# A change to a kernel

A Trainium2 kernel in raw Bass. Each change is traced through the code before it is run; then its result is given, and at the end why.

## The inputs

From the reference program:

~~~python
kernel_name = 'mk_vit_tower_d1_tok_img256_r4_ccaee5'
~~~

The reference program's inputs, by name, type and shape:

~~~text
x: float32 [4, 64, 56, 56]
L0_tok_w1: float32 [192, 64]
L0_tok_b1: float32 [192]
L0_tok_w2: float32 [64, 64]
L0_tok_b2: float32 [64]
L0_tok_pos_emb: float32 [7, 7]
L0_attn_Wq: float32 [64, 64]
L0_attn_Wk: float32 [64, 64]
L0_attn_Wv: float32 [64, 64]
L0_ffn_Wr: float32 [64, 8]
L0_ffn_br: float32 [8]
L0_ffn_W1: float32 [8, 64, 128]
L0_ffn_b1: float32 [8, 128]
L0_ffn_W2: float32 [8, 128, 64]
L0_ffn_b2: float32 [8, 64]
L0_ffn_gamma: float32 [64]
L0_ffn_beta: float32 [64]
~~~

## The kernel

This version passes the check below. Parts that the changes do not touch are left out, as marked.

~~~python
import math
import numpy as np
import concourse.bass as bass
from concourse import mybir
from contextlib import ExitStack
F32 = mybir.dt.float32
F16 = mybir.dt.float16
BF16 = mybir.dt.bfloat16
I32 = mybir.dt.int32
LOW = F16
ALU = mybir.AluOpType
ACT = mybir.ActivationFunctionType
AX = mybir.AxisListType
B, C, HT = 4, 64, 56
WS, NH = 4, 8
WT = WS * WS
NTOK = HT * HT
NW = HT // WS
NPAIR = NW * NW // 2
TILES = -(-NTOK // 128)
UT = 5
UPB = TILES // UT
UNITS = B * UPB
UP = UT * 4
UC = UP * WT
UTOK = UT * 128
HF = UTOK // 2
NE, NF = 8, 128
EPS = 1e-5
RW = HT + 2
RAWW = 6 + HT * RW + 2
KC = 448
NKC = NTOK // KC
CAPACITY = float(math.ceil(B * NTOK * 1.25 / NE))
HEAD_ROWS = 20
C_ID, C_REP, C_HEAD, C_PAR, C_WIN, C_EDGE = 0, 128, 384, 392, 408, 410
C_RANK = C_EDGE + TILES * WT
C_DIAG = C_RANK + NE
C_END = C_DIAG + B
# ... lines 40 to 67 left out
W_END = 722
def vit_tower(nc, x, wts, Wq, Wk, Wv, Wr, br, W1, b1_t, W2, fb2, gamma, beta, cst, out, tok):
    ctx = ExitStack()
    with ctx:
        def sb(name, shape, dt=F32):
            return ctx.enter_context(nc.sbuf_tensor(name, shape, dt))
        def sem(name):
            return ctx.enter_context(nc.semaphore(name))
        bank = [ctx.enter_context(nc.psum_tensor(f"bank{i}", [128, 512], F32)) for i in range(8)]
# ... lines 77 to 81 left out
        cs = sb("cs", [128, C_END])
# ... lines 83 to 96 left out
        def cut(n, dt=F32):
            words = n if dt in (F32, I32) else -(-n // 2)
            a = scr[:, at[0]:at[0] + words]
            at[0] += words
            assert at[0] <= 22300, at[0]
            return a if dt == F32 else a.bitcast(dt)
# ... lines 103 to 121 left out
        GROUP = 5
        NP = 2 * GROUP
        CLOSE = TILES + GROUP + 2
        TAIL = 2
        LEAD = 34
        JOBS = 3
# ... lines 128 to 157 left out
        b2s = cut(B * C).rearrange("p (b c) -> p b c", c=C)
        wq2, wk2, wv2 = (sb(n, [64, 128]) for n in ("wq2", "wk2", "wv2"))
        an = sb("an", [128, 128])
        a3 = sb("a3", [128, 3, 128], BF16)
        wvx = sb("wvx", [128, 66])
        sc = sb("sc", [128, 4])
        wr = sb("wr", [64, NE])
        brr = sb("brr", [B, NE])
        gar, ber = (sb(n, [128, C]) for n in ("gar", "ber"))
        ones = sb("ones", [128, 128])
        S = {n: sem(n) for n in (
            "consts_loaded",
            "win_weights_loaded",
            "glob_weights_loaded",
            "expert_weights_loaded",
            "band_ordered",
# ... lines 174 to 204 left out
            "tokens_transposed",
            "tokens_t_copied",
            "window_phase_done",
            "glob_weights_centred",
            "glob_products_ready",
            "product_max_ready",
            "product_part_ready",
            "job_computed",
            "job_used",
# ... lines 214 to 245 left out
        class Chain:
            def __init__(self, eng, name):
                self.eng, self.sem, self.n = eng, S[name], 0
            def __call__(self, ins, lag=0, meanwhile=None):
                self.n += 1
                ins.then_inc(self.sem, 1)
                if meanwhile:
                    meanwhile()
                if self.n > lag:
                    self.eng.wait_ge(self.sem, self.n - lag)
        def halves(ap):
            return ap.rearrange("p (n q) -> p n q", q=WT)
        def bc(ap, shape):
            return ap.to_broadcast(shape)
        def tk(ap, c=C):
            return ap.rearrange("p (t c) -> p t c", c=c)
        def unit_tiles(u):
            return slice(u * UT, u * UT + UT)
# ... lines 264 to 286 left out
        def band_rows(u):
            s_ = u % UPB
            return list(range(8 * UT * s_ // NW, min(NW, 8 * UT * (s_ + 1) // NW)))
        def band(b, a_):
            return (out[b].rearrange("(a i b j) c -> a b i (j c)", a=NW, i=WS, b=NW)[a_],
                    tok[b].rearrange("(n i j) c -> n i (j c)", i=WS, j=WS)[a_ * NW:(a_ + 1) * NW])
        def job_bank(idx):
            return bank[5 + idx % JOBS]
        SIDES = ((0, 2), (1, 3, 4))
        SIDE_AT = (0, 256)
        def hidden_at(i):
            side = next(z for z in range(2) if i in SIDES[z])
            return SIDE_AT[side] + 128 * SIDES[side].index(i)
        def chosen(n):
            return bank[7 if n == 1 else 1]
        @block.sync
        def _(sp):
            def load_x(b):
                head = HEAD_ROWS if b == 0 else 0
                image = []
                for hf in range(2):
                    off = 4 * (1 - hf)
                    image.append(raw[b % 2][64 * hf:64 * hf + 64, off:off + HT * RW].rearrange("p (r c) -> p r c", c=RW))
                    if head:
                        sp.dma_start(image[hf][:, 0:head, 0:HT], x[b, :, 2:2 + head, :]).then_inc(S["image_head_loaded"], 16)
                for hf, im in enumerate(image):
                    sp.dma_start(im[:, head:HT - 2, 0:HT], x[b, :, 2 + head:HT, :]).then_inc(S[f"image_loaded{b % 2}"], 16)
                    sp.dma_start(im[:, HT - 2:HT, 0:HT], x[b, :, 0:2, :]).then_inc(S[f"image_loaded{b % 2}"], 16)
            sp.dma_start(wt[:, :], wts).then_inc(S["win_weights_loaded"], 16)
            load_x(0)
            load_x(1)
            for d, s in ((wq2, Wq), (wk2, Wk), (wv2, Wv)):
                for hf in range(2):
                    sp.dma_start(d[:, 64 * hf:64 * hf + 64], s).then_inc(S["glob_weights_loaded"], 16)
            sp.dma_start(wr[:, :], Wr).then_inc(S["glob_weights_loaded"], 16)
            sp.dma_start(brr[:, :], br.to_broadcast([B, NE])).then_inc(S["glob_weights_loaded"], 16)
            sp.dma_start(gar[:, :], gamma.to_broadcast([128, C])).then_inc(S["glob_weights_loaded"], 16)
            sp.dma_start(ber[:, :], beta.to_broadcast([128, C])).then_inc(S["glob_weights_loaded"], 16)
            for b in range(2, B):
                sp.wait_ge(S["band_ordered"], NW * (b - 1))
# ... lines 327 to 333 left out
            def bands(u):
                sp.wait_ge(S[f"tokens_out{u % 2}"], 16 * (u // 2 + 1))
                for a_ in band_rows(u)[0::2 if u == UNITS - 1 else 1]:
                    dst, src = band(u // UPB, a_)
                    sp.dma_start(dst, src).then_inc(S["out_stored"], 16)
# ... lines 339 to 346 left out
        NW1 = 16
        NW2 = 16 * (6 + 4)
        @block.gpsimd
        def _(g):
# ... lines 351 to 362 left out
            def wrap(b, r0=0, r1=HT):
                if r1 < HT:
                    g.wait_ge(S["image_head_loaded"], 32)
                else:
                    g.wait_ge(S[f"image_loaded{b % 2}"], 64 * (b // 2 + 1))
                rows = raw[b % 2][64:128, 0:HT * RW].rearrange("p (r c) -> p r c", c=RW)
                ch(g.tensor_copy(rows[:, r0:r1, HT:HT + 2], rows[:, r0:r1, 0:2]))
            def order(b, wi):
                band = raw[b % 2][:, 6 + wi * WS * RW:6 + (wi + 1) * WS * RW].rearrange("p (i c) -> p i c", c=RW)
                src = band[:, :, 0:56].rearrange("p i (m q) -> p m i q", q=8)[:, :, :, 0:4]
                at0 = b * UPB * UC + wi * (NW // 2) * WT
                dst = xw[:, at0:at0 + (NW // 2) * WT].rearrange("p (m i q) -> p m i q", i=WS, q=WS)
                g.tensor_copy(dst, src).then_inc(S["band_ordered"], 1)
                g.wait_ge(S["band_ordered"], NW * b + wi + 1)
            def v_mask(u):
                g.wait_ge(S["repeated_copied"], u + 1)
                if u >= 2:
                    g.wait_ge(S["win_out_ready"], u - 1)
                for q in range(2):
                    r = slice(32 * q, 32 * q + 32)
                    g.tensor_tensor(vb[u % 2][r, :, 16 * q:16 * q + 16], rs[r, :].rearrange("p (n c) -> p n c", c=16),
                                    bc(cs[r, C_PAR:C_PAR + 16].rearrange("p (o c) -> p o c", o=1), [32, 48, 16]), ALU.mult).then_inc(S["values_placed_pool"], 1)
                    g.wait_ge(S["values_placed_pool"], 2 * u + q + 1)
            def s_shift(u):
                g.wait_ge(S["scores_max_ready"], 2 * u + 2)
                s = s1.rearrange("p (n k) -> p n k", k=WT)
                g.tensor_tensor(s, s, bc(mx.rearrange("p (n o) -> p n o", o=1), [128, UT * NH, WT]), ALU.subtract).then_inc(S["scores_shifted"], 1)
                g.wait_ge(S["scores_shifted"], u + 1)
            def p_norm(u):
                g.wait_ge(S["win_exp_ready"], 2 * u + 2)
                g.tensor_tensor(pn.rearrange("p (n k) -> p n k", k=WT), pn.rearrange("p (n k) -> p n k", k=WT),
                                bc(rden.rearrange("p (n o) -> p n o", o=1), [128, UT * NH, WT]), ALU.mult).then_inc(S["win_probs_ready"], 1)
                g.wait_ge(S["win_probs_ready"], u + 1)
            def root(n, stats):
                var, y = (stats[:, k * UT:(k + 1) * UT] for k in (3, 4))
                g.wait_ge(S["variance_ready"], n + 1)
                g.tensor_tensor(y, var, nhalf[:, :], ALU.pow).then_inc(S["root_ready"], 1)
            wrap(0, 0, HEAD_ROWS)
            for wi in range(NW):
                if wi == HEAD_ROWS // WS - 1:
                    wrap(0, HEAD_ROWS)
                order(0, wi)
                if wi == 5:
                    g.wait_ge(S["win_weights_loaded"], NW1)
                    g.tensor_tensor(bias[:, :, :], cs[:, C_EDGE:C_EDGE + TILES * WT].rearrange("p (t k) -> p t k", k=WT),
                                    bc(posq.rearrange("p (o k) -> p o k", o=1), [128, TILES, WT]), ALU.add).then_inc(S["setup_done"], 1)
                    g.wait_ge(S["setup_done"], 2)
            for u in range(UNITS + 3):
                if 1 <= u <= UNITS:
                    s_shift(u - 1)
                if u >= 3:
                    root(u - 3, ln_s[:, :])
                if 1 <= u <= UNITS:
                    p_norm(u - 1)
                if u < UNITS:
                    v_mask(u)
                    b, s_ = u // UPB + 1, u % UPB
                    if b < B:
                        if s_ == 0:
                            wrap(b)
                        for wi in range(3 * s_, min(NW, 3 * s_ + 3)):
                            order(b, wi)
            g.wait_ge(S["product_max_ready"], 1)
            g.partition_all_reduce(sc[:, 1:2], sc[:, 0:1], 128, bass.bass_isa.ReduceOp.max).then_inc(S["product_max_ready"], 1)
            def add_beta(i):
                g.wait_ge(S["expert_input_ready"], i + 1)
                hu = h[:, unit_tiles(i), :]
                ch(g.tensor_tensor(hu, hu, bc(ber[:, :].rearrange("p (o c) -> p o c", o=1), [128, UT, C]), ALU.add))
            g.wait_ge(S["glob_weights_loaded"], NW2)
            for i in range(UNITS - 2):
                root(UNITS + i, ln_s[:, :])
                add_beta(i)
            root(2 * UNITS - 2, ln_s[:, :])
            add_beta(UNITS - 2)
            root(2 * UNITS - 1, ln_s[:, :])
            add_beta(UNITS - 1)
            def out_rest(u):
                g.wait_ge(S["out_normed"], u + 1)
                y3 = tk(y2[u % 2])
                ch(g.tensor_tensor(y3, y3, bc(gar[:, :].rearrange("p (o c) -> p o c", o=1), [128, UT, C]), ALU.mult))
                if u >= 2:
                    g.wait_ge(S[f"tokens_out{u % 2}"], 16 * (u // 2))
                g.tensor_tensor(yo[u % 2], y3, h[:, unit_tiles(u), :], ALU.add).then_inc(S["out_ready"], 1)
                g.wait_ge(S["out_ready"], u + 1)
            def add_second_bias(u):
                g.wait_ge(S["expert_input_transposed"], u + 1)
                g.wait_ge(S["second_weights_ready"], 2 * (u // UPB) + 2)
                x3u = x3[:, unit_tiles(u), :]
                g.tensor_tensor(x3u, x3u, bc(b2s[:, u // UPB, :].rearrange("p (o c) -> p o c", o=1), [128, UT, C]), ALU.add).then_inc(S["residual_biased"], 1)
            add_second_bias(0)
            add_second_bias(1)
# ... lines 454 to 461 left out
        def _(a):
            ch = Chain(a, "scalar_chain")
            a.dma_start(cs[:, :], cst).then_inc(S["consts_loaded"], 16)
            a.wait_ge(S["win_weights_loaded"], NW1)
            a.wait_ge(S["consts_loaded"], 16)
            ch(a.activation(bqs[:, :], bqc, ACT.Copy, scale=float(1 / math.sqrt(C / NH))))
            def x_copy(u):
                b, s_ = u // UPB, u % UPB
                a.wait_ge(S["band_ordered"], NW * b + min(NW, -(-UP * (s_ + 1) // (NW // 2))))
                if u >= 2:
                    a.wait_ge(S["qkv_ready"], u - 1)
                a.activation(xu[u % 2][:, 0:UC], xw[:, u * UC:(u + 1) * UC], ACT.Copy).then_inc(S["x_copied"], 1)
            a.wait_ge(S["buffers_zeroed"], 1)
            x_copy(0)
            for u in range(UNITS + 4):
# ... lines 477 to 515 left out
                if u < UNITS:
# ... lines 517 to 519 left out
                    for q in range(2, 4):
                        r = slice(32 * q, 32 * q + 32)
                        for par in range(2):
                            c0 = 16 * q + 8 * par
                            a.activation(vb[u % 2][r, :, c0:c0 + 8], rs[r, :].rearrange("p (n c) -> p n c", c=16)[:, :, 8 * par:8 * par + 8], ACT.Copy,
                                         scale=cs[r, C_WIN + par:C_WIN + par + 1]).then_inc(S["values_placed_act"], 1)
                if 0 <= g < UNITS:
                    a.wait_ge(S["tokens_transposed"], g + 1)
                    a.activation(xt[:, g * UTOK:(g + 1) * UTOK], bank[2][:, :].bitcast(F16)[:, 0:UTOK], ACT.Copy).then_inc(S["tokens_t_copied"], 1)
                if u + 1 < UNITS:
                    x_copy(u + 1)
            a.wait_ge(S["product_part_ready"], 3)
            a.wait_ge(S["window_phase_done"], 1)
            def q_high(i, hf, idx):
                if i >= 3 and hf == 0:
                    a.wait_ge(S["energies_ready"], 2 * TILES * (i - 2))
                a.wait_ge(S["job_computed"], idx + 1)
                a.activation(qh[i % 3][:, HF * hf:HF * hf + HF], job_bank(idx)[:, 0:HF], ACT.Copy).then_inc(S["query_high"], 1)
            def unnorm(i):
                a.wait_ge(S["step_added"], (i + 1) * TILES)
                if i >= 1:
                    a.wait_ge(S["job_computed"], finish_job[i - 1] + 1)
                for hf in range(2):
                    r = slice(64 * hf, 64 * hf + 64)
                    a.activation(un[r, HF * hf:HF * hf + HF], bank[4][r, 0:HF], ACT.Copy).then_inc(S["sums_copied"], 1)
            for g in range(-LEAD, UNITS * TILES):
# ... lines 546 to 548 left out
                if g >= 0:
# ... lines 550 to 553 left out
                    for hf in range(2):
                        a.wait_ge(S["energies_ready"], 2 * g + hf + 1)
                        a.activation(p32[g % NP][:, HF * hf:HF * hf + HF], bank[(2 * g + hf) % 4][:, 0:HF], ACT.Exp, scale=sc[:, 1:2]).then_inc(S["exp_ready"], 1)
            unnorm(UNITS - 1)
            def pick_expert(n, e0, e1):
                for e in range(e0, e1):
                    m = n * NE + e
                    if m >= 2 * NE:
                        a.wait_ge(S["expert_added"], m - NE + 1)
                    a.activation(pick[e], ident, ACT.Copy, scale=cf[:, m:m + 1]).then_inc(S["diagonal_ready"], 1)
# ... lines 564 to 594 left out
        def _(t):
# ... lines 596 to 599 left out
            for u in range(UNITS + 4):
                e, f, d, g = u - 1, u - 2, u - 3, u - 4
                if 0 <= e < UNITS:
# ... lines 603 to 606 left out
                    for p in range(UP):
                        tt, q = p // 4, p % 4
                        l = t.matmul(bank[5 + tt // 4][32 * q:32 * q + 32, tt % 4 * 128:tt % 4 * 128 + 128],
                                     qb[e % 2][:, p, :], km[:, p, :, :], start=True, stop=True)
                    l.then_inc(S["win_scores_ready"], 1)
                if 0 <= d < UNITS:
# ... lines 613 to 620 left out
                    t.wait_ge(S["repeated_copied"], min(f + 2, UNITS))
                    for i in range(UT):
                        l = t.transpose(bank[3 + i // 4][:, i % 4 * 128:i % 4 * 128 + 128], pn[:, i * 128:i * 128 + 128], ident)
                    l.then_inc(S["probs_transposed"], 1)
                if u < UNITS:
                    t.wait_ge(S["x_copied"], u + 1)
                    if u >= 1:
                        t.wait_ge(S["queries_placed"], 2 * u)
                        t.wait_ge(S["keys_biased"], u)
                        t.wait_ge(S["values_biased"], u)
                    if u >= 3:
                        t.wait_ge(S["win_out_picked"], u - 2)
                    if u >= 5:
                        t.wait_ge(S["tokens_t_copied"], u - 4)
                    t.matmul(bank[0][:, 0:UC], wqb, xw[:, u * UC:(u + 1) * UC], start=True, stop=True)
                    t.matmul(bank[1][:, 0:UC], wkb, xw[:, u * UC:(u + 1) * UC], start=True, stop=True)
                    for j in range(3):
                        l = t.matmul(bank[2][:, 128 * j:128 * j + 128], xu[u % 2][:, 128 * j:128 * j + 128], wvb, start=True, stop=True)
                    l.then_inc(S["qkv_ready"], 1)
                if 0 <= d < UNITS:
                    t.wait_ge(S["win_out_t_copied"], d + 1)
                    for j in range(3):
                        l = t.matmul(bank[7][:, 128 * j:128 * j + 128], ots[:, 128 * j:128 * j + 128], w2b, start=True, stop=True)
                    l.then_inc(S["projection_ready"], 1)
                if u < UNITS:
                    t.wait_ge(S["values_biased"], u + 1)
                    if f >= 0:
                        t.wait_ge(S["probs_t_copied"], 2 * f + 2)
                    if u >= 1:
                        t.wait_ge(S["repeated_copied"], u)
                    for j in range(8):
                        for q in range(4):
                            l = t.matmul(bank[3 + j // 4][32 * q:32 * q + 32, j % 4 * 96:j % 4 * 96 + 96], cs[:, C_REP + 32 * j:C_REP + 32 * j + 32],
                                         v2.rearrange("p (n c) -> p n c", c=C)[:, :, 16 * q:16 * q + 16], start=True, stop=True)
                    l.then_inc(S["values_repeated"], 1)
                if 0 <= g < UNITS:
                    t.wait_ge(S["tokens_normed"], g + 1)
                    t.wait_ge(S["values_biased"], min(u + 1, UNITS))
                    if g >= 1:
                        t.wait_ge(S["tokens_t_copied"], g)
                    for i in range(UT):
                        l = t.transpose(bank[2][:, :].bitcast(F16)[:, i * 128:i * 128 + 128], xnu[:, i, :], id16[:, :])
                    l.then_inc(S["tokens_transposed"], 1)
                if 0 <= f < UNITS:
                    t.wait_ge(S["probs_t_copied"], 2 * f + 2)
                    t.wait_ge(S["values_placed_pool"], 2 * f + 2)
                    t.wait_ge(S["values_placed_act"], 4 * f + 4)
                    if u < UNITS:
                        t.wait_ge(S["queries_placed"], 2 * u + 2)
                        t.wait_ge(S["keys_biased"], u + 1)
                    if f >= 1:
                        t.wait_ge(S["win_out_picked"], f)
                    for p in range(UP):
                        tt, q = p // 4, p % 4
                        w0 = (3 * (p % 8) + p // 8) * 2
                        l = t.matmul(bank[tt // 4][32 * q:32 * q + 32, tt % 4 * 128:tt % 4 * 128 + 128],
                                     pts[:, tt * 128 + 32 * q:tt * 128 + 32 * q + 32], vb[f % 2][:, w0:w0 + 2, :], start=True, stop=True)
                    l.then_inc(S["win_out_ready"], 1)
            t.wait_ge(S["glob_weights_centred"], 3)
            t.wait_ge(S["tokens_t_copied"], UNITS)
            t.matmul(bank[2][:, 0:128], wq2[:, :], wk2[:, :], start=True, stop=True).then_inc(S["glob_products_ready"], 1)
            t.transpose(bank[3][:, 0:64], wv2[:, :], cs[0:64, C_ID:C_ID + 64]).then_inc(S["glob_products_ready"], 1)
            t.wait_ge(S["product_part_ready"], 3)
            t.wait_ge(S["window_phase_done"], 1)
            t.wait_ge(S["tokens_t_copied"], UNITS)
            def xslot(idx):
                if idx >= JOBS:
                    t.wait_ge(S["job_used"], idx - JOBS + 1)
                return job_bank(idx)
            def q_proj(i, hf, idx):
                bk_ = xslot(idx)
                c0 = i * UTOK + hf * HF
                for j in range(3):
                    l = t.matmul(bk_[:, 0:HF], a3[:, j, :], xt[:, c0:c0 + HF], start=j == 0, stop=j == 2)
                l.then_inc(S["job_computed"], 1)
            def q_max(i, n, idx):
                tt, kc = n // NKC, n % NKC
                bk_ = xslot(idx)
                c0 = i // UPB * TILES * 128 + kc * KC
                if n == 0:
                    t.wait_ge(S["query_high"], 2 * i + 2)
                t.matmul(bk_[:, 0:KC], qh[i % 3][:, tt * 128:tt * 128 + 128], xt[:, c0:c0 + KC], start=True, stop=True).then_inc(S["job_computed"], 1)
            def max_rows(i, hf, idx):
                t.wait_ge(S["maxima_ready"], i + 1)
                bk_ = xslot(idx)
                for c0 in (0, 128, 256):
                    lo = hf * HF + c0
                    n = min(128, HF - c0)
                    while n > 0:
                        tt, p0 = lo // 128, lo % 128
                        m = min(n, 128 - p0)
                        l = t.matmul(bk_[0:64, lo - hf * HF:lo - hf * HF + m], zm[:, tt, :], id16[:, p0:p0 + m], start=True, stop=True)
                        lo += m
                        n -= m
                l.then_inc(S["job_computed"], 1)
            def finish(i, _, idx):
                t.wait_ge(S["sums_copied"], 2 * i + 2)
                bk_ = xslot(idx)
                for j in range(UT):
                    l = t.matmul(bk_[:, 66 * j:66 * j + 66], un[:, 128 * j:128 * j + 128], wvx[:, :], start=True, stop=True)
                l.then_inc(S["job_computed"], 1)
            def energies(i, k):
                s = i * TILES + k
                if k == 0:
                    t.wait_ge(S["job_used"], shift_job[i] + 2)
                kt = i // UPB * TILES + k
                for hf in range(2):
                    n = 2 * s + hf
                    if n >= 4:
                        t.wait_ge(S["exp_ready"], n - 3)
                    for j, q in enumerate((qh, ql)):
                        l = t.matmul(bank[n % 4][:, 0:HF], xt[:, kt * 128:kt * 128 + 128], q[i % 3][:, HF * hf:HF * hf + HF], start=j == 0, stop=j == 1)
                    l.then_inc(S["energies_ready"], 1)
            def values(s):
                i, k = s // TILES, s % TILES
                kt = i // UPB * TILES + k
                if k == 0 and i >= 1:
                    t.wait_ge(S["sums_copied"], 2 * i)
                t.wait_ge(S["exp_ready"], 2 * s + 2)
                for hf in range(2):
                    l = t.matmul(bank[4][64 * hf:64 * hf + 64, 0:HF], xv[:, kt, :], p32[s % NP][:, HF * hf:HF * hf + HF], start=k == 0, stop=k == TILES - 1)
                l.then_inc(S["step_added"], 1)
# ... lines 743 to 752 left out
            def keep_warm(bk_, n):
                for _ in range(n):
                    t.matmul(bk_[:, 0:HF], xt[:, 0:128], xt[:, 0:HF], start=True, stop=True)
            t.wait_ge(S["exp_ready"], 2 * UNITS * TILES)
            t.wait_ge(S["expert_input_ready"], UNITS - 1)
            for b in range(B - 1):
                t.matmul(bank[4][0:64, 384 + b:385 + b], acc3[:, b, :], ones[:, 0:1], start=True, stop=True)
            for i in range(TILES):
                if i == TILES - UT:
# ... lines 762 to 765 left out
            t.wait_ge(S["router_step_vector"], 1)
            t.matmul(bank[6][0:B, 16:16 + NE], acc3t[0:64, :], wr[:, :], start=True, stop=True).then_inc(S["router_step_tensor"], 1)
            keep_warm(bank[2], 8)
            t.wait_ge(S["router_step_vector"], 2)
            t.matmul(bank[6][0:B, 32:32 + NE], ones[0:B, 0:B], rt[0:B, 0:NE], start=True, stop=True).then_inc(S["router_step_tensor"], 1)
            keep_warm(bank[2], 36)
            t.wait_ge(S["router_step_vector"], 3)
            t.matmul(bank[6][:, 64:64 + 4 * B * NE], ones[0:B, :], cf[0:B, :], start=True, stop=True).then_inc(S["router_step_tensor"], 1)
            def select(n, e0, e1):
                if n >= 2 and e0 == 0:
                    t.wait_ge(S["second_weights_ready"], n)
                for e in range(e0, e1):
                    if n == 1:
                        t.wait_ge(S["diagonal_ready_vector"], e + 1)
                    else:
                        t.wait_ge(S["diagonal_ready"], (n * NE if n == 0 else (n - 1) * NE) + e + 1)
                    t.matmul(chosen(n)[:, 0:NF + 2 * C], (pick1 if n == 1 else pick)[e], wd[:, e, :], start=e == 0, stop=e == NE - 1)\
                        .then_inc(S["expert_added"], 1)
            def second(u):
                if u >= 2:
                    t.wait_ge(S["expert_out_read"], u - 1)
                if u % UPB == 0:
                    t.wait_ge(S["second_weights_ready"], 2 * (u // UPB) + 2)
                t.wait_ge(S["hidden_ready"], 4 * u + 4)
                for i in range(UT):
                    for k in range(2):
                        l = t.matmul(bank[6 + u % 2][:, C * i:C * i + C], hs[u % 2][k][:, hidden_at(i):hidden_at(i) + 128],
                                     w2s[:, 2 * (u // UPB) + k, :], start=k == 0, stop=k == 1)
                l.then_inc(S["expert_out_ready"], 1)
            def turn(u):
                if u >= 1:
                    t.wait_ge(S["expert_input_t_copied"], u)
                for j, i in enumerate((0, 2, 3)):
                    pair = x3[:, u * UT + i:u * UT + i + 2, :].rearrange("p t c -> p (t c)")
                    l = t.transpose(bank[0][:, 128 * j:128 * j + 128], pair, ident)
                l.then_inc(S["expert_input_transposed"], 1)
# ... lines 802 to 805 left out
            for u in range(UNITS):
# ... lines 807 to 811 left out
                for k in range(2):
                    for side in range(2):
# ... lines 814 to 816 left out
                        r, w = slice(64 * side, 64 * side + 64), 128 * len(SIDES[side])
                        t.matmul(bank[2 + n][:, 0:w], w1s[r, 2 * (u // UPB) + k, :], xt3[u % 2][r, 0:w], start=True, stop=True).then_inc(S["hidden_sums_ready"], 1)
                r = u % UPB
                if u // UPB + 1 < B and r >= 1:
# ... lines 821 to 827 left out
        def _(v_):
            v = v_
            ch = Chain(v, "vector_chain")
            NORM = 6
            def norm_stage(n, j, src, dst, masked, signal=None, meanwhile=None):
                s, m, q, var, y = (ln_s[:, k * UT:(k + 1) * UT] for k in range(5))
                c3, q3 = tk(ln_c[:, :]), tk(ln_q[:, :])
                if j == 0:
                    ch(v.tensor_reduce(s, src, AX.X, ALU.add), 0, meanwhile)
                    ch(v.tensor_scalar(m, s, 1.0 / C, None, ALU.mult), 0, meanwhile)
                elif j == 1:
                    ch(v.tensor_tensor(c3, src, bc(m.rearrange("p (t o) -> p t o", o=1), [128, UT, C]), ALU.subtract), 0, meanwhile)
                elif j == 2:
                    ch(v.tensor_tensor(q3, c3, c3, ALU.mult), 0, meanwhile)
                elif j == 3:
                    ch(v.tensor_reduce(q, q3, AX.X, ALU.add), 0, meanwhile)
                elif j == 4:
                    v.tensor_scalar(var, q, 1.0 / C, EPS, ALU.mult, ALU.add).then_inc(S["variance_ready"], 1)
                else:
                    v.wait_ge(S["root_ready"], n + 1)
                    if masked:
                        ch(v.tensor_tensor(y, y, valid[:, :], ALU.mult))
                    n = dst.shape[-1]
                    l = v.tensor_tensor(dst, c3[:, :, 0:n], bc(y.rearrange("p (t o) -> p t o", o=1), [128, UT, n]), ALU.mult)
                    if signal is None:
                        ch(l)
                    else:
                        l.then_inc(signal, 1)
            def split(src, dst, n):
                ch(v.tensor_copy(dst[:, :, 0:n], src[:, :, 0:n]))
                return v.tensor_tensor(dst[:, :, C:C + n], src[:, :, 0:n], dst[:, :, 0:n], ALU.subtract)
            ch(v.memset(o, 0.0))
            for x_ in xu:
                ch(v.memset(x_, 0.0))
            ch(v.memset(xnu[:, :, :], 1.0))
            for b_ in qb:
                ch(v.memset(b_, 0.0))
            ch(v.memset(vb[0], 0.0))
            v.memset(vb[1], 0.0).then_inc(S["buffers_zeroed"], 1)
            v.wait_ge(S["consts_loaded"], 16)
            v.wait_ge(S["win_weights_loaded"], NW1)
            for u in range(UNITS + 3):
                e, w, d = u - 1, u - 2, u - 3
                if 0 <= e < UNITS:
                    v.wait_ge(S["win_scores_ready"], e + 1)
                    if e >= 1:
                        v.wait_ge(S["win_exp_ready"], 2 * e)
                    if e == 0:
                        v.wait_ge(S["setup_done"], 2)
                    t0 = e % UPB * UT
                    for i, n in ((0, 4), (1, 1)):
                        dst = s1[:, 512 * i:512 * i + 128 * n].rearrange("p (t h k) -> p t h k", h=NH, k=WT)
                        src = bank[5 + i][:, 0:128 * n].rearrange("p (t h k) -> p t h k", h=NH, k=WT)
                        bb = bc(bias[:, t0 + 4 * i:t0 + 4 * i + n, :].rearrange("p t (o k) -> p t o k", o=1), [128, n, NH, WT])
                        l = v.tensor_tensor(dst, src, bb, ALU.add)
                        if i == 0:
                            ch(l, 1)
                            score_part = ch.n
                        else:
                            l.then_inc(S["scores_max_ready"], 1)
                if u < UNITS:
                    v.wait_ge(S["qkv_ready"], u + 1)
                    if u >= 1:
                        v.wait_ge(S["values_repeated"], u)
                    v.tensor_tensor(v2.rearrange("p (n c) -> p n c", c=128), bank[2][:, 0:384].rearrange("p (n c) -> p n c", c=128),
                                    bc(bvr.rearrange("p (o c) -> p o c", o=1), [128, 3, 128]), ALU.add).then_inc(S["values_biased"], 1)
                if 0 <= e < UNITS:
                    v.wait_ge(S["vector_chain"], score_part)
                    v.wait_ge(S["scores_max_ready"], 2 * e + 1)
                    v.tensor_reduce(mx, s1.rearrange("p (n k) -> p n k", k=WT), AX.X, ALU.max).then_inc(S["scores_max_ready"], 1)
                heads = list(range(NH)) if u < UNITS else []
                def next_key():
                    if heads:
                        hh = heads.pop(0)
                        v.tensor_scalar(km[:, :, hh, :], halves(kk), cs[:, C_HEAD + hh:C_HEAD + hh + 1], None, ALU.mult).then_inc(S["key_head_masked"], 1)
                if d >= 0:
                    v.wait_ge(S["projection_ready"], d + 1)
                    hu = h[:, unit_tiles(d), :]
                    l = v.tensor_tensor(hu, bank[7][:, 0:UT * C].rearrange("p (t c) -> p t c", c=C),
                                        bc(b2r.rearrange("p (o c) -> p o c", o=1), [128, UT, C]), ALU.add)
                    l.then_inc(S["residual_ready"], 1)
                    v.wait_ge(S["residual_ready"], d + 1)
                    if d >= 1:
                        v.wait_ge(S["tokens_normed"], d)
                if u < UNITS:
                    v.wait_ge(S["keys_biased"], u + 1)
                if d >= 0:
                    xvu = xv[:, unit_tiles(d), 0:63]
                    for j in range(NORM - 1):
                        norm_stage(d, j, hu, None, False, None, next_key)
                while heads:
                    next_key()
                if 0 <= e < UNITS:
                    v.wait_ge(S["win_exp_ready"], 2 * e + 1)
                    if e >= 1:
                        v.wait_ge(S["win_probs_ready"], e)
                    ch(v.tensor_reduce(den, pn.rearrange("p (n k) -> p n k", k=WT), AX.X, ALU.add), 1)
                    den_done = ch.n
                o3 = o.rearrange("p (t c) -> p t c", c=C)
                pair = [bank[i][:, 0:128 * n].rearrange("p (t w c) -> p t w c", w=2, c=C) for i, n in ((0, 4), (1, 1))]
                if 0 <= w < UNITS:
# ... lines 929 to 931 left out
                    for i, n in ((0, 4), (1, 1)):
                        ch(v.tensor_scalar(o3[:, 4 * i:4 * i + n, :], pair[i][:, :, 0, :], cs[:, C_WIN:C_WIN + 1], None, ALU.mult), 1)
                    o_done = ch.n
                if 0 <= e < UNITS:
                    v.wait_ge(S["vector_chain"], den_done)
                    v.reciprocal(rden, den).then_inc(S["win_exp_ready"], 1)
                if 0 <= w < UNITS:
                    for i, n in ((0, 4), (1, 1)):
                        v.wait_ge(S["vector_chain"], o_done - 1 + i)
                        l = v.scalar_tensor_tensor(o3[:, 4 * i:4 * i + n, :], pair[i][:, :, 1, :], cs[:, C_WIN + 1:C_WIN + 2], o3[:, 4 * i:4 * i + n, :],
                                                   ALU.mult, ALU.add)
                        if i == 0:
                            ch(l, 1)
                        else:
                            v.wait_ge(S["vector_chain"], ch.n)
                            l.then_inc(S["win_out_picked"], 1)
                if d >= 0:
                    norm_stage(d, NORM - 1, hu, xvu, d % UPB == UPB - 1)
                    if d >= 1:
                        v.wait_ge(S["tokens_transposed"], d)
                    if d % UPB == UPB - 1:
                        ch(v.tensor_copy(xnu[:, :, 63:64], valid[:, :].rearrange("p (t o) -> p t o", o=1)))
                    elif d % UPB == 0 and d:
                        ch(v.tensor_copy(xnu[:, :, 63:64], ones[:, 0:UT].rearrange("p (t o) -> p t o", o=1)))
                    split(xvu, xnu, 63).then_inc(S["tokens_normed"], 1)
            v.wait_ge(S["glob_weights_loaded"], NW2)
            for wgt in (wq2, wk2, wv2):
                for hf in (1, 0):
                    l = v.tensor_scalar(wgt[:, 64 * hf:64 * hf + 64], wgt[:, 64 * hf:64 * hf + 64], wgt[:, 63:64], None, ALU.subtract)
                    if hf:
                        ch(l)
                l.then_inc(S["glob_weights_centred"], 1)
            v.wait_ge(S["glob_products_ready"], 2)
            ch(v.tensor_copy(wvx[:, 0:64], bank[3][:, 0:64]))
            ch(v.tensor_tensor(wvx[:, 64:66], cs[:, C_ID + 63:C_ID + 65], cs[:, C_ID + 127:C_ID + 129], ALU.add))
            ch(v.tensor_copy(an[:, :], bank[2][:, 0:128]))
            v.tensor_reduce(sc[:, 0:1], an[:, :], AX.X, ALU.max, apply_absolute_value=True).then_inc(S["product_max_ready"], 1)
            v.wait_ge(S["product_max_ready"], 2)
            ch(v.tensor_scalar(sc[:, 1:2], sc[:, 1:2], 1e-30, None, ALU.max))
            ch(v.reciprocal(sc[:, 2:3], sc[:, 1:2]))
            ch(v.tensor_scalar(an[:, :], an[:, :], sc[:, 2:3], None, ALU.mult))
            for j in range(3):
                v.tensor_copy(a3[:, j, :], an[:, :]).then_inc(S["product_part_ready"], 1)
                if j < 2:
                    v.wait_ge(S["product_part_ready"], j + 1)
                    ch(v.tensor_tensor(an[:, :], an[:, :], a3[:, j, :], ALU.subtract))
            v.wait_ge(S["tokens_t_copied"], UNITS)
            v.wait_ge(S["win_out_ready"], UNITS)
            ch(v.memset(un, 0.0))
            v.memset(zm, 0.0).then_inc(S["window_phase_done"], 1)
            v.wait_ge(S["window_phase_done"], 1)
            def q_low(i, hf, idx):
                v.wait_ge(S["query_high"], 2 * i + hf + 1)
                c = slice(HF * hf, HF * hf + HF)
                v.tensor_tensor(ql[i % 3][:, c], job_bank(idx)[:, 0:HF], qh[i % 3][:, c], ALU.subtract).then_inc(S["job_used"], 1)
            def k_max(i, n, idx):
                v.wait_ge(S["job_computed"], idx + 1)
                if n == 0 and i >= 2:
                    v.wait_ge(S["maxima_ready"], i - 1)
                v.tensor_reduce(mxk[i % 2][:, n // NKC, n % NKC:n % NKC + 1], job_bank(idx)[:, 0:KC], AX.X, ALU.max).then_inc(S["job_used"], 1)
            def q_shift(i, n, idx):
                v.wait_ge(S["job_computed"], idx + 1)
                c = slice(HF * n, HF * n + HF)
                v.tensor_tensor(qh[i % 3][32:64, c], job_bank(idx)[32:64, 0:HF], qh[i % 3][32:64, c], ALU.add).then_inc(S["job_used"], 1)
            def top(i):
                v.wait_ge(S["job_used"], maxima_jobs[i])
                if i >= 1:
                    v.wait_ge(S["job_computed"], shift_job[i - 1] + 2)
                ch(v.tensor_reduce(mq, mxk[i % 2], AX.X, ALU.max))
                v.tensor_scalar(zm[:, :, 63:64], mq.rearrange("p (t o) -> p t o", o=1), -1.0, None, ALU.mult).then_inc(S["maxima_ready"], 1)
            def close(i, idx):
                v.wait_ge(S["job_computed"], idx + 1)
                pr = job_bank(idx)[:, 0:66 * UT].rearrange("p (t c) -> p t c", c=66)
                a3_ = tk(att)
                ch(v.reciprocal(rd.rearrange("p (t o) -> p t o", o=1), pr[:, :, 64:65]))
                ch(v.tensor_scalar(rd, rd, float(C) ** -0.5, None, ALU.mult))
                l = v.tensor_tensor(a3_, pr[:, :, 0:C], bc(rd.rearrange("p (t o) -> p t o", o=1), [128, UT, C]), ALU.mult)
                l.then_inc(S["job_used"], 1)
                v.wait_ge(S["job_used"], idx + 1)
                hu = h[:, unit_tiles(i), :]
                ch(v.tensor_tensor(hu, hu, a3_, ALU.add))
            def close_norm(i, j):
                norm_stage(UNITS + i, j, h[:, unit_tiles(i), :], x3[:, unit_tiles(i), :], i % UPB == UPB - 1, S["expert_input_ready"])
            for g in range(-LEAD, UNITS * TILES + TAIL):
                for kind, i, n, idx in jobs.get(g, ()):
                    if kind == "F":
                        close(i, idx)
                    elif kind == "T":
                        q_shift(i, n, idx)
                    elif kind == "Q":
                        q_low(i, n, idx)
                    else:
# ... lines 1024 to 1031 left out
                if j == NORM + 6 and i % UPB == UPB - 1 and 0 <= i < UNITS - 1:
                    b = i // UPB
                    v.wait_ge(S["expert_input_ready"], i + 1)
                    ch(v.tensor_reduce(acc3[:, b, :], x3[:, b * TILES:(b + 1) * TILES, :].rearrange("p t c -> p c t"), AX.X, ALU.add))
            close(UNITS - 1, finish_job[UNITS - 1])
            for j in range(NORM):
                close_norm(UNITS - 1, j)
            v.wait_ge(S["router_step_tensor"], 1)
            v.tensor_scalar(acc3t[0:64, :], bank[4][0:64, 384:384 + B], 1.0 / NTOK, None, ALU.mult).then_inc(S["router_step_vector"], 1)
            v.wait_ge(S["router_step_tensor"], 2)
            R = lambda j, n=NE: rt[0:B, 8 * j:8 * j + n]
            ch(v.tensor_tensor(R(1), bank[6][0:B, 16:16 + NE], brr[:, :], ALU.add))
            def softmax(src, dst, k):
                ch(v.tensor_reduce(R(2, 1), src, AX.X, ALU.max))
                v.tensor_scalar(R(3), src, R(2, 1), None, ALU.subtract).then_inc(S["logits_shifted"], 1)
                v.wait_ge(S["router_exp_ready"], k)
                ch(v.tensor_reduce(R(5, 1), R(4), AX.X, ALU.add))
                ch(v.reciprocal(R(6, 1), R(5, 1)))
                return v.tensor_scalar(dst, R(4), R(6, 1), None, ALU.mult)
            softmax(R(1), R(0), 1).then_inc(S["router_step_vector"], 1)
            v.wait_ge(S["router_step_tensor"], 3)
            ch(v.reciprocal(R(7), bank[6][0:B, 32:32 + NE]))
            ch(v.tensor_scalar(R(9), R(7), CAPACITY / NTOK, 1.0, ALU.mult, ALU.min))
            ch(v.tensor_tensor(R(9), R(9), R(0), ALU.mult))
            ch(softmax(R(9), R(1), 2))
            rank = cs[0:B, C_RANK:C_RANK + NE]
            ch(v.max(R(10), R(1)))
            for k in range(2):
                hot = R(12 + k)
                ch(v.scalar_tensor_tensor(R(14), R(1), R(10)[:, k:k + 1], rank, ALU.is_equal, ALU.mult))
                ch(v.tensor_reduce(R(15, 1), R(14), AX.X, ALU.max))
                ch(v.tensor_scalar(hot, rank, R(15, 1), None, ALU.is_equal))
                if k == 0:
                    ch(v.scalar_tensor_tensor(R(1), hot, -2.0, R(1), ALU.mult, ALU.add))
            v.tensor_scalar(R(17, 2), R(10)[:, 0:2], R(10)[:, 0:1], None, ALU.subtract).then_inc(S["logits_shifted"], 1)
            v.wait_ge(S["router_exp_ready"], 3)
            ch(v.tensor_reduce(R(5, 1), R(18, 2), AX.X, ALU.add))
            ch(v.reciprocal(R(6, 1), R(5, 1)))
            ch(v.tensor_scalar(R(19, 2), R(18, 2), R(6, 1), None, ALU.mult))
            hot2 = rt[0:B, 8 * 12:8 * 14]
            gated = rt[0:B, 8 * 14:8 * 16]
            ch(v.tensor_tensor(gated.rearrange("p (k e) -> p k e", k=2), hot2.rearrange("p (k e) -> p k e", k=2),
                               bc(R(19, 2).rearrange("p (k o) -> p k o", o=1), [B, 2, NE]), ALU.mult))
            cf4 = cf[0:B, :].rearrange("p (z b n) -> p z b n", z=2, b=B)
            diag = bc(cs[0:B, C_DIAG:C_DIAG + B].rearrange("p (b o) -> p b o", o=1), [B, B, 2 * NE])
            for z, part in enumerate((hot2, gated)):
                l = v.tensor_tensor(cf4[:, z], bc(part.rearrange("p (o n) -> p o n", o=1), [B, B, 2 * NE]), diag, ALU.mult)
# ... lines 1079 to 1087 left out
            for e in range(NE):
                v.tensor_scalar(pick1[e], ident, cf[:, NE + e:NE + e + 1], None, ALU.mult).then_inc(S["diagonal_ready_vector"], 1)
            v.wait_ge(S["expert_weights_loaded"], 16 * 5)
            ch(v.tensor_reduce(gate, cz[:, 1], AX.X, ALU.add), 1)
            picked = w2f.rearrange("p (n e) -> p n e", e=NE)
            ch(v.tensor_tensor(picked, cz[:, 0], bc(b1d.rearrange("p (o e) -> p o e", o=1), [128, 2 * B, NE]), ALU.mult))
            ch(v.tensor_reduce(b1s, picked, AX.X, ALU.add))
            def choose(n):
                v.wait_ge(S["expert_added"], NE * n + NE)
                b2_ = b2s[:, n // 2, :]
                w1p, w2p, b2p, gt = chosen(n)[:, 0:128], chosen(n)[:, 128:192], chosen(n)[:, 192:256], gate[:, n:n + 1]
                v.tensor_copy(w1s[:, n, :], w1p).then_inc(S["first_weights_ready"], 1)
                if n % 2 == 0:
                    ch(v.tensor_scalar(b2_, b2p, gt, None, ALU.mult))
                else:
                    ch(v.scalar_tensor_tensor(b2_, b2p, gt, b2_, ALU.mult, ALU.add))
                v.wait_ge(S["first_weights_ready"], n + 1)
                v.tensor_scalar(w2s[:, n, :], w2p, gt, None, ALU.mult).then_inc(S["second_weights_ready"], 1)
            choose(0)
            choose(1)
            def norm_tail(u):
                y = ln_s3[u % 2][:, 4 * UT:5 * UT]
                v.wait_ge(S["root_ready"], 2 * UNITS + u + 1)
                if u >= 2:
                    v.wait_ge(S["out_ready"], u - 1)
                v.tensor_tensor(tk(y2[u % 2]), tk(ln_c3[u % 2]), bc(y.rearrange("p (t o) -> p t o", o=1), [128, UT, C]), ALU.mult)\
                    .then_inc(S["out_normed"], 1)
            for u in range(UNITS):
# ... lines 1116 to 1120 left out
                y3 = tk(y1)
                l = v.tensor_tensor(y3, bank[6 + u % 2][:, 0:UT * C].rearrange("p (t c) -> p t c", c=C), x3[:, unit_tiles(u), :], ALU.add)
                l.then_inc(S["expert_out_read"], 1)
                v.wait_ge(S["expert_out_read"], u + 1)
                s, m, q, var = (ln_s3[u % 2][:, k * UT:(k + 1) * UT] for k in range(4))
                c3, q3 = tk(ln_c3[u % 2]), tk(ln_q[:, :])
                ch(v.tensor_reduce(s, y3, AX.X, ALU.add))
                ch(v.tensor_scalar(m, s, 1.0 / C, None, ALU.mult))
                ch(v.tensor_tensor(c3, y3, bc(m.rearrange("p (t o) -> p t o", o=1), [128, UT, C]), ALU.subtract))
                ch(v.tensor_tensor(q3, c3, c3, ALU.mult))
                if u >= 1:
                    norm_tail(u - 1)
                ch(v.tensor_reduce(q, q3, AX.X, ALU.add))
                v.tensor_scalar(var, q, 1.0 / C, EPS, ALU.mult, ALU.add).then_inc(S["variance_ready"], 1)
            norm_tail(UNITS - 1)
_W = ["x", "wts", "Wq", "Wk", "Wv", "Wr", "br", "W1", "b1_t", "W2", "fb2", "gamma", "beta", "cst"]
def kernel(**i):
# ... lines 1138 to 1144 left out
    for hf in range(2):
# ... lines 1146 to 1160 left out
    for name in _W:
        arrays[f"in_{name}"] = np.ascontiguousarray(given[name])
        args.append(nc.dram_tensor(f"in_{name}", arrays[f"in_{name}"].shape, mybir.dt.from_np(arrays[f"in_{name}"].dtype), kind="ExternalInput").ap())
    args.append(nc.dram_tensor("out", (B, NTOK, C), F32, kind="ExternalOutput").ap())
    args.append(nc.dram_tensor("tokens", (B, TILES * 128, C), F32, kind="Internal").ap())
# ... lines 1166 to 1169 left out
~~~

## The check

Each version is built for the chip and then run in the instruction-level simulator with its race detector on. The run must end, and the outputs must be finite and agree with the reference within bounds. A version can fail by a data race, a semaphore race, a deadlock, NaN or inf, wrong values, a read of memory that it has not written, or a refusal by the build. The simulator fills memory that was never written with NaN and refuses most reads of bytes that still belong to an earlier tile.

## Change 1, to the kernel above

~~~diff
--- before.py
+++ after.py
@@ -422,8 +422,9 @@
                             wrap(b)
                         for wi in range(3 * s_, min(NW, 3 * s_ + 3)):
                             order(b, wi)
-            g.wait_ge(S["product_max_ready"], 1)
-            g.partition_all_reduce(sc[:, 1:2], sc[:, 0:1], 128, bass.bass_isa.ReduceOp.max).then_inc(S["product_max_ready"], 1)
+                if u == 7:
+                    g.wait_ge(S["product_max_ready"], 1)
+                    g.partition_all_reduce(sc[:, 1:2], sc[:, 0:1], 128, bass.bass_isa.ReduceOp.max).then_inc(S["product_max_ready"], 1)
             def add_beta(i):
                 g.wait_ge(S["expert_input_ready"], i + 1)
                 hu = h[:, unit_tiles(i), :]
@@ -639,6 +640,11 @@
                     l.then_inc(S["qkv_ready"], 1)
                 if 0 <= d < UNITS:
                     t.wait_ge(S["win_out_t_copied"], d + 1)
+                    if d == 1:
+                        t.wait_ge(S["glob_weights_centred"], 3)
+                        t.matmul(bank[7][:, 384:512], wq2[:, :], wk2[:, :], start=True, stop=True).then_inc(S["glob_products_ready"], 1)
+                    elif d == 2:
+                        t.transpose(bank[7][:, 384:448], wv2[:, :], cs[0:64, C_ID:C_ID + 64]).then_inc(S["glob_products_ready"], 1)
                     for j in range(3):
                         l = t.matmul(bank[7][:, 128 * j:128 * j + 128], ots[:, 128 * j:128 * j + 128], w2b, start=True, stop=True)
                     l.then_inc(S["projection_ready"], 1)
@@ -676,10 +682,6 @@
                         l = t.matmul(bank[tt // 4][32 * q:32 * q + 32, tt % 4 * 128:tt % 4 * 128 + 128],
                                      pts[:, tt * 128 + 32 * q:tt * 128 + 32 * q + 32], vb[f % 2][:, w0:w0 + 2, :], start=True, stop=True)
                     l.then_inc(S["win_out_ready"], 1)
-            t.wait_ge(S["glob_weights_centred"], 3)
-            t.wait_ge(S["tokens_t_copied"], UNITS)
-            t.matmul(bank[2][:, 0:128], wq2[:, :], wk2[:, :], start=True, stop=True).then_inc(S["glob_products_ready"], 1)
-            t.transpose(bank[3][:, 0:64], wv2[:, :], cs[0:64, C_ID:C_ID + 64]).then_inc(S["glob_products_ready"], 1)
             t.wait_ge(S["product_part_ready"], 3)
             t.wait_ge(S["window_phase_done"], 1)
             t.wait_ge(S["tokens_t_copied"], UNITS)
@@ -856,6 +858,34 @@
             def split(src, dst, n):
                 ch(v.tensor_copy(dst[:, :, 0:n], src[:, :, 0:n]))
                 return v.tensor_tensor(dst[:, :, C:C + n], src[:, :, 0:n], dst[:, :, 0:n], ALU.subtract)
+            def centre_weights():
+                v.wait_ge(S["glob_weights_loaded"], NW2)
+                for wgt in (wq2, wk2, wv2):
+                    for hf in (1, 0):
+                        l = v.tensor_scalar(wgt[:, 64 * hf:64 * hf + 64], wgt[:, 64 * hf:64 * hf + 64], wgt[:, 63:64], None, ALU.subtract)
+                        if hf:
+                            ch(l)
+                    l.then_inc(S["glob_weights_centred"], 1)
+            def take_product(u):
+                if u == 1:
+                    v.wait_ge(S["glob_products_ready"], 1)
+                    ch(v.tensor_copy(an[:, :], bank[7][:, 384:512]))
+                elif u == 2:
+                    v.wait_ge(S["glob_products_ready"], 2)
+                    ch(v.tensor_copy(wvx[:, 0:64], bank[7][:, 384:448]))
+            def product_max():
+                ch(v.tensor_tensor(wvx[:, 64:66], cs[:, C_ID + 63:C_ID + 65], cs[:, C_ID + 127:C_ID + 129], ALU.add))
+                v.tensor_reduce(sc[:, 0:1], an[:, :], AX.X, ALU.max, apply_absolute_value=True).then_inc(S["product_max_ready"], 1)
+            def product_parts():
+                v.wait_ge(S["product_max_ready"], 2)
+                ch(v.tensor_scalar(sc[:, 1:2], sc[:, 1:2], 1e-30, None, ALU.max))
+                ch(v.reciprocal(sc[:, 2:3], sc[:, 1:2]))
+                ch(v.tensor_scalar(an[:, :], an[:, :], sc[:, 2:3], None, ALU.mult))
+                for j in range(3):
+                    v.tensor_copy(a3[:, j, :], an[:, :]).then_inc(S["product_part_ready"], 1)
+                    if j < 2:
+                        v.wait_ge(S["product_part_ready"], j + 1)
+                        ch(v.tensor_tensor(an[:, :], an[:, :], a3[:, j, :], ALU.subtract))
             ch(v.memset(o, 0.0))
             for x_ in xu:
                 ch(v.memset(x_, 0.0))
@@ -902,6 +932,7 @@
                         v.tensor_scalar(km[:, :, hh, :], halves(kk), cs[:, C_HEAD + hh:C_HEAD + hh + 1], None, ALU.mult).then_inc(S["key_head_masked"], 1)
                 if d >= 0:
                     v.wait_ge(S["projection_ready"], d + 1)
+                    take_product(d)
                     hu = h[:, unit_tiles(d), :]
                     l = v.tensor_tensor(hu, bank[7][:, 0:UT * C].rearrange("p (t c) -> p t c", c=C),
                                         bc(b2r.rearrange("p (o c) -> p o c", o=1), [128, UT, C]), ALU.add)
@@ -954,27 +985,12 @@
                     elif d % UPB == 0 and d:
                         ch(v.tensor_copy(xnu[:, :, 63:64], ones[:, 0:UT].rearrange("p (t o) -> p t o", o=1)))
                     split(xvu, xnu, 63).then_inc(S["tokens_normed"], 1)
-            v.wait_ge(S["glob_weights_loaded"], NW2)
-            for wgt in (wq2, wk2, wv2):
-                for hf in (1, 0):
-                    l = v.tensor_scalar(wgt[:, 64 * hf:64 * hf + 64], wgt[:, 64 * hf:64 * hf + 64], wgt[:, 63:64], None, ALU.subtract)
-                    if hf:
-                        ch(l)
-                l.then_inc(S["glob_weights_centred"], 1)
-            v.wait_ge(S["glob_products_ready"], 2)
-            ch(v.tensor_copy(wvx[:, 0:64], bank[3][:, 0:64]))
-            ch(v.tensor_tensor(wvx[:, 64:66], cs[:, C_ID + 63:C_ID + 65], cs[:, C_ID + 127:C_ID + 129], ALU.add))
-            ch(v.tensor_copy(an[:, :], bank[2][:, 0:128]))
-            v.tensor_reduce(sc[:, 0:1], an[:, :], AX.X, ALU.max, apply_absolute_value=True).then_inc(S["product_max_ready"], 1)
-            v.wait_ge(S["product_max_ready"], 2)
-            ch(v.tensor_scalar(sc[:, 1:2], sc[:, 1:2], 1e-30, None, ALU.max))
-            ch(v.reciprocal(sc[:, 2:3], sc[:, 1:2]))
-            ch(v.tensor_scalar(an[:, :], an[:, :], sc[:, 2:3], None, ALU.mult))
-            for j in range(3):
-                v.tensor_copy(a3[:, j, :], an[:, :]).then_inc(S["product_part_ready"], 1)
-                if j < 2:
-                    v.wait_ge(S["product_part_ready"], j + 1)
-                    ch(v.tensor_tensor(an[:, :], an[:, :], a3[:, j, :], ALU.subtract))
+                if u == 3:
+                    centre_weights()
+                elif u == 6:
+                    product_max()
+                elif u == 8:
+                    product_parts()
             v.wait_ge(S["tokens_t_copied"], UNITS)
             v.wait_ge(S["win_out_ready"], UNITS)
             ch(v.memset(un, 0.0))
~~~

### Trace

1. The hunks in order.
- Pool: the wait on `product_max_ready` and `partition_all_reduce` on `sc` move from after the window loop to the end of trip u == 7.
- Tensor, projection block: at d == 1 there is a wait for `glob_weights_centred` 3 and a matmul into `bank[7][:, 384:512]`. At d == 2 there is a transpose into `bank[7][:, 384:448]`. Each increments `glob_products_ready`.
- Tensor, after the loop: the old pair into banks 2 and 3 goes, with its waits on `glob_weights_centred` and one of two on `tokens_t_copied`.
- Vector helpers: `centre_weights`, `take_product`, `product_max`, `product_parts`, on `wq2 wk2 wv2 an wvx sc a3`.
- Vector loop: `take_product(d)` comes after the `projection_ready` wait.
- Vector loop end: helpers at u == 3, 6 and 8 replace the block after the loop.

2. Sizes: UNITS = 20, UT = 5, UC = 320. Projection matmuls write columns 0:384 of bank 7, and `hu` reads 0:320. Scores use `bank[5 + tt // 4]` with tt up to 4, so banks 5 and 6. The new 384:512 is 128 fp32 words, ending exactly at the bank's 2 KiB. The lines that transpose `o` for the projection (613 to 620) are left out, so their bank is not visible; `ots` is 384 wide. `wq2` and `wk2` are [64, 128], so the product is [128, 128]. The transpose of [64, 128] gives [128, 64]. Shapes match the `an` and `wvx[:, 0:64]` destinations.

3. Does a start flag in bank 7 spoil another accumulation? The Trainium skill's PSUM page says `first_mm` clears the written bits of the whole bank in the quadrants written, not the data. Every printed bank 7 matmul of this phase has start=True and stop=True, so none adds to an earlier one. The product's bytes at 384:512 survive the three projection matmuls, which touch 0:384.

4. Can the tensor wait at d == 1 (u = 4) deadlock? It needs vector to finish u = 3. Vector at u = 3 waits for `win_scores_ready` 3, `qkv_ready` 4, `projection_ready` 1 (d = 0) and the window output of w = 1; tensor issues all of them within its own u = 3. Vector also needs `root_ready` 1: Pool calls `root(0)` at u = 3 after `s_shift(2)`, and `s_shift(2)` needs `scores_max_ready` 6, which vector posts earlier in u = 3. `win_probs_ready` 2 comes from `p_norm(1)` at Pool u = 2. `tokens_transposed` is not waited for at d = 0. Nothing there needs tensor's u = 4 projection block.

`centre_weights` also waits for `glob_weights_loaded` 160. Sync issues six copies of Wq, Wk, Wv plus four more, ten in all, before its first `band_ordered` wait. Ten times 16 is 160, so this wait ends.

5. Does the d == 1 matmul at tensor u = 4 hit vector's read of bank 7 for d = 0? Tensor in u = 4 waits `win_out_picked` u - 2 = 2 in its qkv block, ahead of the projection block. Vector posts the second `win_out_picked` at u = 3 (w = 1), after `v.wait_ge(S["residual_ready"], d + 1)` for d = 0 has confirmed the read's completion. The collision is excluded.

6. Does vector's read of the product overlap tensor writes? In vector u = 4, `projection_ready` 2 is met only after the last projection matmul; the Trainium skill's tensor page states matmuls complete in program order. `glob_products_ready` 1 is then already posted. The copy to `an` goes through `ch` with lag 0, so vector waits for completion. It posts `win_out_picked` 3 later in the same trip. Tensor at u = 5 waits for `win_out_picked` 3 before the d == 2 transpose overwrites 384:448.

The same holds for `take_product(2)` in vector u = 5: tensor at u = 6 waits for 4, posted after it. A left-out transpose of `o` would read what that same pick writes, though its own wait is not printed.

7. Semaphore values. `glob_products_ready` has two increments, both from tensor; the second is behind the `win_out_picked` 3 wait, so the wait for 1 sees only the first. `glob_weights_centred` gets three from vector, all needed. Tensor's d == 2 transpose reads `wv2` after the d == 1 wait for 3. `product_max_ready`: vector posts 1 at the end of u = 6, Pool waits for 1 and posts 2, vector waits for 2 at the end of u = 8. No second increment can stand in for the first.

8. Can Pool's wait at the end of u = 7 block vector? Pool's own `s_shift(6)` in that trip needs `scores_max_ready` 14, posted by vector at u = 7, which follows `product_max()` at the end of u = 6. So the value is present already. Vector at the end of u = 8 needs Pool past u = 7; Pool's needs there (`win_exp_ready` 14, `variance_ready` 5, `repeated_copied` 8, `win_out_ready` 6) come from trips that do not depend on vector's u = 9. No cycle forms.

9. Are the operands written first? `an` is written at vector u = 4, `wvx[:, 0:64]` at u = 5, `sc[:, 0:1]` at u = 6 before Pool reads it, and `sc[:, 1:2]` by Pool before vector's update. These are separate `sb` tensors, not slices of `scr`, so moving them into the window phase aliases no window buffer in the printed allocation.

10. Do the `Chain` counts break? `score_part` is consumed before `take_product`; `den_done` and `o_done` are recorded after it. The end-of-trip helpers run after both are used. Their lag-0 calls wait for the whole chain, which only strengthens order.

11. Formerly vector waited for Pool's reduction after Pool's entire loop, before `memset(un)` and `window_phase_done`. Is any last Pool access now unordered? `v_mask(19)` posts `values_placed_pool` 40 and tensor waits for 40 before the last `win_out_ready`. `s_shift(19)` and `p_norm(19)` feed the probabilities vector and tensor consume. `root(19)` is awaited through `root_ready`; image ordering through `band_ordered` and `x_copied`. Vector still waits `win_out_ready` 20 and `tokens_t_copied` 20, so these accesses precede the memsets.

For PSUM, scalar's last bank 2 read posts `tokens_t_copied` 20, and vector's bank 7 read at d = 19 precedes `window_phase_done`. Tensor and scalar keep `product_part_ready` 3 and `window_phase_done`.

12. Weighing: the arithmetic on the product is unchanged, only earlier and in another bank. The riskiest new access is the d == 2 transpose over columns that vector reads into `an`; `t.wait_ge(S["win_out_picked"], u - 2)` with u = 5 closes it. What remains is unseen use of bank 7 in the left-out lines. The forecast is that the version passes.

Verdict before the run: it passes the check (chance of passing: 88 in 100).

### Result

The version passed the check. It also gave the right result on a Trainium2 chip.

## Why change 1 passed

A near version failed with a data race:

~~~text
PsumBankConflict: PSUM bank conflict (core 0): DVE READ(bank1) and the earlier PE WRITE(bank1) both use PSUM bank 1, partitions 0-31, and nothing orders them: the earlier instruction is PE instruction #359 and engine DVE is only synchronized with PE instructions through #357.
Prior Instruction I-5074 :  PE Matmult out=[dt.float32@bank1_set+320:[[512, 128], [1, 64]]] in=[dt.float32@cs_set:[[822, 64], [1, 64]], dt.float32@wv2_set:[[128, 64], [1, 128]]] start_tensor_calc=True stop_tensor_calc=True is_transpose=True tile_size=(64, 128) tile_position=(0, 0)  update:S[glob_products_ready]++1
[cut]
~~~

From that version to this one (the hunks that bear on the fault; 2 others are left out):

~~~diff
--- before.py
+++ after.py
@@ -641,4 +641,9 @@
                 if 0 <= d < UNITS:
                     t.wait_ge(S["win_out_t_copied"], d + 1)
+                    if d == 1:
+                        t.wait_ge(S["glob_weights_centred"], 3)
+                        t.matmul(bank[7][:, 384:512], wq2[:, :], wk2[:, :], start=True, stop=True).then_inc(S["glob_products_ready"], 1)
+                    elif d == 2:
+                        t.transpose(bank[7][:, 384:448], wv2[:, :], cs[0:64, C_ID:C_ID + 64]).then_inc(S["glob_products_ready"], 1)
                     for j in range(3):
                         l = t.matmul(bank[7][:, 128 * j:128 * j + 128], ots[:, 128 * j:128 * j + 128], w2b, start=True, stop=True)
@@ -678,8 +683,4 @@
                                      pts[:, tt * 128 + 32 * q:tt * 128 + 32 * q + 32], vb[f % 2][:, w0:w0 + 2, :], start=True, stop=True)
                     l.then_inc(S["win_out_ready"], 1)
-                if u == 4:
-                    t.wait_ge(S["glob_weights_centred"], 3)
-                    t.matmul(bank[1][:, 384:512], wq2[:, :], wk2[:, :], start=True, stop=True).then_inc(S["glob_products_ready"], 1)
-                    t.transpose(bank[1][:, 320:384], wv2[:, :], cs[0:64, C_ID:C_ID + 64]).then_inc(S["glob_products_ready"], 1)
             t.wait_ge(S["product_part_ready"], 3)
             t.wait_ge(S["window_phase_done"], 1)
@@ -866,9 +867,13 @@
                             ch(l)
                     l.then_inc(S["glob_weights_centred"], 1)
+            def take_product(u):
+                if u == 1:
+                    v.wait_ge(S["glob_products_ready"], 1)
+                    ch(v.tensor_copy(an[:, :], bank[7][:, 384:512]))
+                elif u == 2:
+                    v.wait_ge(S["glob_products_ready"], 2)
+                    ch(v.tensor_copy(wvx[:, 0:64], bank[7][:, 384:448]))
             def product_max():
-                v.wait_ge(S["glob_products_ready"], 2)
-                ch(v.tensor_copy(wvx[:, 0:64], bank[1][:, 320:384]))
                 ch(v.tensor_tensor(wvx[:, 64:66], cs[:, C_ID + 63:C_ID + 65], cs[:, C_ID + 127:C_ID + 129], ALU.add))
-                ch(v.tensor_copy(an[:, :], bank[1][:, 384:512]))
                 v.tensor_reduce(sc[:, 0:1], an[:, :], AX.X, ALU.max, apply_absolute_value=True).then_inc(S["product_max_ready"], 1)
             def product_parts():
@@ -928,4 +933,5 @@
                 if d >= 0:
                     v.wait_ge(S["projection_ready"], d + 1)
+                    take_product(d)
                     hu = h[:, unit_tiles(d), :]
                     l = v.tensor_tensor(hu, bank[7][:, 0:UT * C].rearrange("p (t c) -> p t c", c=C),
~~~

The easiest place to break is a product write sharing a PSUM bank with a VectorE read.

The near version wrote bank 1 after `l.then_inc(S["win_out_ready"], 1)`. Its message names PE #359, the `wv2` transpose at `bank1_set+320`, against a DVE read of bank 1, with DVE synchronized only through #357. The reader is likely the pick through `pair`: the value it needs is posted before the two product instructions. The columns differ, but the message reports the conflict by bank and partitions. The skill's PSUM page likewise guards by bank and quadrant, not by address.

This version puts each product in bank 7, ahead of the projection matmuls. Vector passes `v.wait_ge(S["projection_ready"], d + 1)` before `take_product(d)` and before reading `hu`'s source. That increment sits on the last projection matmul, and the tensor page says matmuls complete in program order, so it covers the product as well.

In the other direction, tensor waits for `win_out_picked` at `u - 2`: 2 at u = 4, 3 at u = 5, 4 at u = 6. Vector posts these after its bank 7 reads for d = 0, 1 and 2, completed through the `residual_ready` wait and `ch`. The start flags erase no sum, because the printed matmuls there are single groups.

The trace in hindsight. The forecast was right. Steps 5 and 6 decided it: both orders on bank 7, by `win_out_picked` 2, 3 and 4 one way and `projection_ready` the other. Recounted: 20 units, ten copies giving 160, `scores_max_ready` 14, `values_placed_pool` 40. 

Step 2 left the bank of the `o` transposes open, and step 12 kept unseen bank 7 use as its doubt. The run shows no conflict in the simulator, and the chip gave the right result. Steps 4 and 8 also leaned on scalar lines left out; the run ended, which settles the deadlock doubt.

To carry over. When a matmul is slipped into a bank used by another engine, check that the semaphore this engine's next read of that bank waits on is posted after the new write, even if the columns are disjoint. Check also that the new write waits for the previous read.
